# A change to a kernel

A Trainium2 kernel in raw Bass. Each change is traced through the code before it is run; then its result is given, and at the end why.

## The inputs

From the reference program:

~~~python
kernel_name = 'mk_xattn_ffn_d1_seqx_r8_339f2f'
~~~

The reference program's inputs, by name, type and shape:

~~~text
x: float32 [16, 56, 256]
ctx_2048: float32 [16, 1500, 256]
L0_xattn_q_w: float32 [256, 2048]
L0_xattn_q_b: float32 [2048]
L0_xattn_k_w: float32 [256, 2048]
L0_xattn_k_b: float32 [2048]
L0_xattn_v_w: float32 [256, 2048]
L0_xattn_v_b: float32 [2048]
L0_xattn_ki_w: float32 [256, 2048]
L0_xattn_ki_b: float32 [2048]
L0_xattn_vi_w: float32 [256, 2048]
L0_xattn_vi_b: float32 [2048]
L0_xattn_o_w: float32 [2048, 256]
L0_xattn_o_b: float32 [256]
L0_xattn_nq_s: float32 [2048]
L0_xattn_nkt_s: float32 [2048]
L0_xattn_nki_s: float32 [2048]
L0_ffn_router_w: float32 [32, 256]
L0_ffn_expert_bias: float32 [32]
L0_ffn_gate_w: float32 [32, 128, 256]
L0_ffn_up_w: float32 [32, 128, 256]
L0_ffn_down_w: float32 [32, 256, 128]
L0_ffn_shared_gate_w: float32 [128, 256]
L0_ffn_shared_up_w: float32 [128, 256]
L0_ffn_shared_down_w: float32 [256, 128]
~~~

## The kernel

This version passes the check below. Parts that the changes do not touch are left out, as marked.

~~~python
import concourse.bass as bass
from concourse import mybir
from contextlib import ExitStack
F32 = mybir.dt.float32
F32R = mybir.dt.float32r
ACT = mybir.ActivationFunctionType
ALU = mybir.AluOpType
ds = bass.ds
P = 128
B, S, DIM = 16, 56, 256
NC = DIM // P
N = B * S
H, D = 16, 128
INNER = H * D
N_IMG, L = 257, 1500
GB = 4
NG = B // GB
GN = GB * S
HS = H * S
HALF = HS // 2
IMG_TILES = -(-N_IMG // P)
TXT_TILES = -(-(L - N_IMG) // P)
# ... lines 23 to 28 stand in the diff
NTOK = N // TOK
EPS_RMS, EPS_LN = 1e-6, 1e-5
E, K_TOP, I = 32, 4, 128
ALPHA = 7.0
SMALL = {"qb": 0, "nq": 16, "kb": 32, "nk": 64, "vb": 96, "ob": 128, "end": 130}
STAGE_RING, CTX_RING, WRING = 3, 4, 4
RANK_RING = 4
SAFE_SCORE = 79.0
CREDIT = {"scores_done": UNITS, "av_done": UNITS, "exp_done": 2, "probs_split": 2, "sum_added": 2,
          "sum_split": 4, "stage_used": TILES, "u_text_copied": 2, "o_copied": 2, "w_low": WRING, "w_used": WRING, "y_done": WRING, "v_done": WRING, "q_copied": 2, "squares_summed": WRING,
          "q_scaled": 2, "u_copied": 2, "v_copied": WRING, "v_split": WRING, "q_split": WRING, "y_added": 1, "recip_ready": 1, "o_scaled": 1, "norm_summed": 1, "max_tile_done": 1, "judgement_read": 1, "sum_wide": 1, "max_scores": 1}
def slot(t, ring):
    return t % ring if t < TILES - 1 else ring
def rank_slot(t):
    s = int(t >= IMG_TILES)
    start, end = (0, IMG_TILES) if s == 0 else (IMG_TILES, TILES)
    mine = lambda k: 2 * s + (k - start) % 2
    return mine(t), (0, t - 2) if t - 2 >= start else (1, max(k for k in range(start, end) if mine(k) == mine(t)))
def before(t, ring):
    if t == TILES - 1:
        return 1, t
    if t >= ring:
        return 0, t - ring
    return 1, max(k for k in range(TILES - 1) if k % ring == t)
def layer_norm(nc, ctx, tag, xT, keep, banks):
    sem = lambda n: ctx.enter_context(nc.semaphore(f"{tag}_{n}"))
    sums, centred, squared, var, var_eps, rstd, rstd_wide, done = [
        sem(n) for n in ("sums", "centred", "squared", "var", "var_eps", "rstd", "rstd_wide", "done")]
# ... lines 57 to 60 left out
    def tensor(pe, ones, ident, meanwhile=(lambda: None, lambda: None)):
        for half in range(2):
# ... lines 63 to 82 left out
    def vector(dve, meanwhile=(lambda: None, lambda: None)):
# ... lines 84 to 97 left out
        for c in range(NC):
            nc.vector.tensor_tensor(keep(c), keep(c), wide, ALU.mult).then_inc(done, 1)
# ... lines 100 to 103 left out
def build(nc, xT_in, ctx_in, qw_in, kw_in, kwb_in, vw_in, small_in, router_in, bias_in, ffn_in, out):
    ctx = ExitStack()
    with ctx:
        def sb(name, shape, dt=F32, stack=ctx):
            return stack.enter_context(nc.sbuf_tensor(name, shape, dt))
        def sem(name, stack=ctx):
            return stack.enter_context(nc.semaphore(name))
        probs_dram = nc.dram_tensor("probs_by_expert", [E + 1, N], F32, kind="Internal").ap()
        psum = ctx.enter_context(nc.psum_tensor("psum", [P, 8, 512], F32))
        xT = sb("xT", [P, NC, N])
        ident = sb("ident", [P, P])
        ones = sb("ones", [P, P])
        minus_half = sb("minus_half", [P, 16])
        attn = ExitStack()
        with attn:
            small = sb("small", [P, SMALL["end"]], stack=attn)
            key_scale = sb("key_scale", [P, 2, H], stack=attn)
            bias_cols = sb("bias_cols", [P, H, 4], stack=attn)
            bias_high = sb("bias_high", [P, H, 4], F32R, attn)
            bias_low = sb("bias_low", [P, H, 4], F32R, attn)
            v_bias = sb("v_bias", [P, H], stack=attn)
            x_high = sb("x_high", [P, NC, N], F32R, attn)
            x_low = sb("x_low", [P, NC, N], F32R, attn)
            gram_high = sb("gram_high", [P, 2, NC, DIM], F32R, attn)
            gram_low = sb("gram_low", [P, 2, NC, DIM], F32R, attn)
            twice_wb = sb("twice_wb", [P, 2, DIM], stack=attn)
# ... lines 130 to 144 stand in the diff
        sem = lambda n: ctx.enter_context(nc.semaphore(n))
        KW = 4
        WB = DIM + 2
# ... lines 148 to 152 left out
        bb_ready, cols_ready, cols_wide = sem("bb_ready"), sem("cols_ready"), sem("cols_wide")
        GRAM = 3
# ... lines 155 to 160 stand in the diff
        gram_high_ready, gram_split = sem("gram_high_ready"), sem("gram_split")
        x_high_ready, x_split = sem("x_high_ready"), sem("x_split")
        ln_pe, ln_dve, ln_pool, ln_done = layer_norm(
# ... lines 164 to 177 left out
        @block.gpsimd
        def _(gp):
# ... lines 180 to 185 stand in the diff
            ln_pool(gp, minus_half)
        @block.tensor
        def _(pe):
            def gram(heads):
                for h in heads:
                    pe.wait_ge(kw_split, h + 1)
                    for s in range(2):
                        high, low = [x[:, h % 2, s * WB:(s + 1) * WB] for x in (kw_high, kw_low)]
                        for c in range(NC):
                            out, cols = psum[:, GRAM + s * NC + c, 0:WB], slice(c * P, (c + 1) * P)
# ... lines 196 to 209 left out
            nc.tensor.matmul(psum[:, 0, 0:2], ones[:, :], bb_cols[:, :], start=True, stop=True).then_inc(cols_wide, 1)
        @block.scalar
        def _(act):
            def split(heads):
                for h in heads:
                    act.wait_ge(kw_loaded[h % KW], 16 * (h // KW + 1))
                    if h >= 2:
                        act.wait_ge(kw_used, h - 1)
                    nc.scalar.activation(kw_high[:, h % 2, :], kw[:, h % KW, :], ACT.Copy).then_inc(kw_high_ready, 1)
# ... lines 219 to 222 left out
            for c in range(NC):
                act.wait_ge(ln_done, c + 1)
                nc.scalar.activation(x_high[:, c, :], xn[:, c, :], ACT.Copy).then_inc(x_high_ready, 1)
# ... lines 226 to 230 left out
        def _(dve):
            dve.wait_ge(const_ready, 1)
            nc.vector.tensor_copy(ones_r[:, :], ones[:, :])
            nc.vector.tensor_scalar(rank_w[:, :, :], ones[:, 0:1].to_broadcast([P, RANK_RING, P]), 0.0, None,
                                    ALU.mult).then_inc(scale_ready, 1)
            dve.wait_ge(scale_ready, 1)
            for s in range(2):
                for row in (32 * s, 64 + 32 * s):
                    nc.vector.tensor_copy(rank_w[row:row + 1, 2 * s:2 * s + 2, :],
                                          ones[row:row + 1, :].unsqueeze(1).to_broadcast([1, 2, P]))\
                        .then_inc(scale_ready, 1)
            dve.wait_ge(small_loaded, 16)
            for s in range(2):
                nc.vector.scalar_tensor_tensor(key_scale[:, s, :], nk[:, s, :], float(D) ** -0.5, nq, ALU.mult,
                                               ALU.mult).then_inc(scale_ready, 1)
            dve.wait_ge(scale_ready, 7)
            for s in range(2):
                for i in range(2):
                    nc.vector.tensor_tensor(bias_cols[:, :, s + 2 * i], kb[:, s, :], key_scale[:, s, :], ALU.mult)\
                        .then_inc(bias_ready, 1)
            nc.vector.tensor_tensor(v_bias[:, :], vb[:, 0, :], vb[:, 1, :], ALU.add).then_inc(scale_ready, 1)
            dve.wait_ge(bias_high_ready, 1)
            dve.wait_ge(bias_ready, 4)
            nc.vector.tensor_tensor(bias_low[:, :, :], bias_cols[:, :, :], bias_high[:, :, :].bitcast(F32),
                                    ALU.subtract).then_inc(bias_split, 1)
            for s in range(2):
# ... lines 257 to 269 stand in the diff
                nc.vector.tensor_tensor(x_low[:, c, :], xn[:, c, :], x_high[:, c, :].bitcast(F32), ALU.subtract)\
                    .then_inc(x_split, 1)
            split(range(9, H))
            dve.wait_ge(gram_high_ready, 1)
            nc.vector.tensor_copy(wb_cols[:, :], psum[:, GRAM:GRAM + 4, DIM]).then_inc(cols_ready, 1)
            nc.vector.tensor_tensor(gram_low[:, :, :, :].rearrange("p s c n -> p (s c) n"),
                                    psum[:, GRAM:GRAM + 4, 0:DIM],
                                    gram_high[:, :, :, :].bitcast(F32).rearrange("p s c n -> p (s c) n"),
                                    ALU.subtract).then_inc(gram_split, 1)
            dve.wait_ge(cols_wide, 1)
            nc.vector.tensor_scalar(twice_wb[:, :, :], psum[:, 1:3, 0:DIM], 2.0, None, ALU.mult).then_inc(gram_split, 1)
# ... lines 281 to 287 stand in the diff
        names = {}
        def sem(n):
            names[n] = ctx.enter_context(nc.semaphore(n))
            return names[n]
# ... lines 292 to 298 stand in the diff
        is_safe = sb("is_safe", [1, 1], mybir.dt.int32)
# ... lines 300 to 313 left out
        stage = sb("stage", [P, STAGE_RING + 1, 2 * DIM])
        q_square = stage[:, 2, 0:2 * GN].rearrange("p (a n) -> p a n", a=2)
        square_w_ring = stage[:, 3, 0:WRING * (1 + 2 * H)].rearrange("p (a n) -> p a n", a=WRING)
        c_high = sb("c_high", [P, CTX_RING + 1, 2 * DIM], F32R)
        c_low = sb("c_low", [P, CTX_RING + 1, 2 * DIM], F32R)
# ... lines 319 to 324 stand in the diff
        p_high = sb("p_high", [P, 2, HALF], F32R)
        p_low = sb("p_low", [P, 2, HALF], F32R)
        zeros = sb("zeros", [P, 1])
        p_sum = sb("p_sum", [P, 4, HALF])
        p_sum_high = sb("p_sum_high", [P, HALF], F32R)
        p_sum_low = sb("p_sum_low", [P, HALF], F32R)
        taken = lambda i, col, cols: shared[:, i, col:col + cols]
# ... lines 332 to 334 left out
        r_high, r_low = [[taken(i, 2 * WCOLS, RCOLS), taken(i, 2 * WCOLS + RCOLS, RCOLS), flat2(parts[:, :, :]),
                          taken(i, 2 * WCOLS + 2 * RCOLS, RCOLS)] for i, parts in enumerate((p_high, p_low))]
        ow_high, ow_low = [[taken(i, 2 * WCOLS + 3 * RCOLS, DIM), c[:, CTX_RING, 0:DIM], c[:, CTX_RING, DIM:2 * DIM],
                            sums[:, 0:DIM]] for i, (c, sums) in enumerate(((c_high, p_sum_high), (c_low, p_sum_low)))]
# ... lines 339 to 345 stand in the diff
        flat = q_raw[:, :, :].rearrange("p h n -> p (h n)")
# ... lines 347 to 351 left out
        inverse = p_low[:, 0, 0:2 * TILES].rearrange("p (t r) -> p t r", r=2)
        negative = p_low[:, 1, 0:2 * HS // P]
# ... lines 354 to 362 left out
        zeros_stored = sem("zeros_stored")
        ctx_high, ctx_low, ctx_twice, stage_used = sem("ctx_high"), sem("ctx_low"), sem("ctx_twice"), sem("stage_used")
        gram_done, norm_summed, key_norm = sem("gram_done"), sem("norm_summed"), sem("key_norm")
        u_high_ready, u_split = sem("u_high_ready"), sem("u_split")
        scores_done, exp_done, probs_split, av_done = (
            sem("scores_done"), sem("exp_done"), sem("probs_split"), sem("av_done"))
        sum_added, sum_high_ready, sum_split = sem("sum_added"), sem("sum_high_ready"), sem("sum_split")
        sum_wide, recip_ready, o_copied, o_scaled = sem("sum_wide"), sem("recip_ready"), sem("o_copied"), sem("o_scaled")
# ... lines 371 to 384 left out
        y_done, y_added = sem("y_done"), sem("y_added")
        block = ctx.enter_context(nc.Block())
        def last_unit_of_buffer(it, t):
            back, k = before(t, CTX_RING)
            return UNITS * (it - back) + 2 * k + 2 + CREDIT["av_done"]
        def w_index(g, phase, h):
            return 3 * H * g + H * phase + h
        def batches(eng, g, body, tail):
            body(GB * g, 0, False, True)
# ... lines 394 to 424 left out
        def _(sp):
            def load_tile(it, t):
                back, k = before(t, STAGE_RING)
                sp.wait_ge(stage_used, TILES * (it - back) + k + 1 + CREDIT["stage_used"])
                sp.dma_start(stage[:, slot(t, STAGE_RING), :], ctx_in[ds(TILES * it + t, 1), :, :]
                             .rearrange("a p n -> p (a n)")).then_inc(ctx_loaded[slot(t, STAGE_RING)], 16)
# ... lines 431 to 436 left out
            def load_rank(it, t):
                i, (back, k) = rank_slot(t)
                sp.wait_ge(scores_done, UNITS * (it - back) + 2 * k + 2 + CREDIT["scores_done"])
# ... lines 440 to 442 left out
            def maxima(it, bl):
# ... lines 444 to 455 left out
                for s in range(2):
                    for row in (32 * s + 1, 32 * s + 2):
                        sp.dma_start(rank_rows[row:row + 1, ds(bl, 1), :].rearrange("p a n -> p (a n)").bitcast(F32),
                                     negative_dram[ds(it, 1), 7 * s:7 * s + 7, :].rearrange("a k n -> a (k n)"))\
                            .then_inc(max_stored, 16)
            def no_maxima():
# ... lines 462 to 476 stand in the diff
                    for t in range(TILES):
                        load_tile(*ahead(GB * g + j, t + PREP))
# ... lines 479 to 482 left out
        def _(pe):
            pe.sem_inc(scores_done, CREDIT["scores_done"])
            pe.sem_inc(av_done, CREDIT["av_done"])
# ... lines 486 to 495 left out
            def queries(g):
# ... lines 497 to 499 left out
                def products(h, i, nth, last):
                    pe.wait_ge(w_low_ready, w_index(g, 0, h) + 1 + CREDIT["w_low"])
                    pe.wait_ge(q_copied, H * g + h - 1 + CREDIT["q_copied"])
                    for c in range(NC):
                        cols = slice(c * P, (c + 1) * P)
# ... lines 505 to 531 left out
            def absorb(g):
                def products(h, i, nth, last):
# ... lines 534 to 539 left out
                    for s in range(2):
                        for c in range(NC):
                            cols = slice(s * DIM + c * P, s * DIM + (c + 1) * P)
# ... lines 543 to 558 left out
            def scores(it, bl, u):
                t, half = divmod(u, 2)
                s, k = int(t >= IMG_TILES), slot(t, CTX_RING)
                cols = slice(half * HALF, (half + 1) * HALF)
                if t in (0, IMG_TILES):
                    pe.wait_ge(u_split, 4 * it + 2 * s + half + 1)
# ... lines 565 to 569 left out
                pe.wait_ge(exp_done, UNITS * it + u - 1 + CREDIT["exp_done"])
                out = psum[:, SC + half, 0:HALF]
                for c in range(NC):
                    w = slice(c * P, (c + 1) * P)
                    three(out, c_high[:, k, w], c_low[:, k, w], u_high[:, 2 * s + c, cols], u_low[:, 2 * s + c, cols],
                          c == 0, False)
                nc.tensor.matmul(out, rank_w[:, rank_slot(t)[0], :], rank_rows[:, ds(bl, 1), cols].rearrange("p a n -> p (a n)"),
                                 start=False, stop=True).then_inc(scores_done, 1)
# ... lines 578 to 587 stand in the diff
                                 p_high[0:n, half, :], p_low[0:n, half, :], first, last_tile)
                last.then_inc(av_done, 1)
            def sums(it, s, half):
# ... lines 591 to 593 left out
                nc.tensor.matmul(psum[:, SUM, 0:HALF], ones_r[:, :], p_sum_high[:, :], start=True, stop=False)
                nc.tensor.matmul(psum[:, SUM, 0:HALF], ones_r[:, :], p_sum_low[:, :], start=False, stop=True)\
# ... lines 596 to 619 left out
            def outputs(g):
                def values(h, i, nth, last):
# ... lines 622 to 624 left out
                    for k in range(4):
                        cols, r = slice(k * P, (k + 1) * P), slice(k * GN, (k + 1) * GN)
# ... lines 627 to 629 left out
                def project(h, i, nth, last):
                    pe.wait_ge(v_split, H * g + h + 1 + CREDIT["v_split"])
                    for c in range(NC):
                        cols = slice(c * P, (c + 1) * P)
# ... lines 634 to 640 left out
            def maxima(it, bl):
                pe.wait_ge(max_u_split, it + 1)
                for t in range(TILES):
# ... lines 644 to 650 left out
                    for half in range(2):
                        cols = slice(half * HALF, (half + 1) * HALF)
# ... lines 653 to 670 left out
            pe.wait_ge(start_ready, START_STEPS)
            for t in range(PREP - 1):
                gram(0, t)
            with pe.Fori(0, NG) as g:
                pe.wait_ge(y_added, g + CREDIT["y_added"])
                queries(g)
                absorb(g)
                pe.wait_ge(u_copied, H * (g + 1) + CREDIT["u_copied"])
# ... lines 679 to 685 stand in the diff
            act.sem_inc(exp_done, CREDIT["exp_done"])
            act.sem_inc(q_copied, CREDIT["q_copied"])
            act.sem_inc(u_copied, CREDIT["u_copied"])
            act.sem_inc(v_copied, CREDIT["v_copied"])
            act.sem_inc(o_copied, CREDIT["o_copied"])
            def copy(out, in_, **kw):
                return nc.scalar.activation(out, in_, ACT.Copy, **kw)
            def loaded(g, phase, i, nth):
                act.wait_ge(w_loaded[i], 16 * (3 * (H // WRING) * g + (H // WRING) * phase + nth + 1))
            def queries(g):
# ... lines 696 to 705 left out
                copy(q_rms_wide[:, :], psum[:, 2, 0:GN]).then_inc(q_wide_copied, 1)
            def absorb(g):
                def ready(h, i, nth, last):
                    loaded(g, 1, i, nth)
                    act.wait_ge(w_used, 2 * H * g + H + h - WRING + 1 + CREDIT["w_used"])
                    for s in range(2):
                        cols = slice(s * DIM, (s + 1) * DIM)
# ... lines 713 to 715 left out
                    copy(r_high[i][:, 0:GN], q_hat[:, i, :]).then_inc(q_high_ready, 1)
# ... lines 717 to 724 left out
            def prepare(it, t):
                k, st = slot(t, CTX_RING), slot(t, STAGE_RING)
                per = len([x for x in range(TILES) if slot(x, STAGE_RING) == st])
                nth = len([x for x in range(t) if slot(x, STAGE_RING) == st])
                act.wait_ge(ctx_loaded[st], 16 * (per * it + nth + 1))
                act.wait_ge(av_done, last_unit_of_buffer(it, t))
                copy(c_high[:, k, :], stage[:, st, :]).then_inc(ctx_high, 1)
            def split_u(it, bl, s, half):
                last = UNITS * (it - 1) + (2 * IMG_TILES if s == 0 else UNITS)
                act.wait_ge(scores_done, last + CREDIT["scores_done"])
                cols = slice(half * HALF, (half + 1) * HALF)
                copy(u_high[:, 2 * s:2 * s + 2, cols], rows_uo[:, ds(4 * bl + 2 * s, 2), cols])\
                    .then_inc(u_high_ready, 1)
            def exponentials(it, u):
                t, half = divmod(u, 2)
                act.wait_ge(scores_done, UNITS * it + u + 1 + CREDIT["scores_done"])
                if half == 0:
                    act.wait_ge(key_norm, TILES * it + t + 1)
                act.wait_ge(av_done, UNITS * it + u - 1 + CREDIT["av_done"])
# ... lines 744 to 763 stand in the diff
                        split_u(it, bl, 0, half)
                for step in range(UNITS):
# ... lines 766 to 769 left out
                    if step % 2 == 0:
# ... lines 771 to 778 stand in the diff
                for step in range(3):
                    carried(it, bl, step)
            def outputs(g):
                def ready(h, i, nth, last):
                    loaded(g, 2, i, nth)
                    act.wait_ge(v_done, H * g + h - WRING + 1 + CREDIT["v_done"])
                    copy(w_high[i], v_stage[:, i, 0:WCOLS]).then_inc(w_high_ready, 1)
                    act.wait_ge(o_scaled, 4 * GB * (g + 1) + CREDIT["o_scaled"])
                    uo = rows_uo[:, :, ds(h * S, S)].rearrange("p (b r) q -> p r b q", b=GB)
                    copy(r_high[i].rearrange("p (r b q) -> p r b q", r=4, b=GB), uo).then_inc(o_high_ready, 1)
                def take(h, i, nth, last):
                    act.wait_ge(v_done, H * g + h + 1 + CREDIT["v_done"])
                    act.wait_ge(v_split, H * g + h - WRING + 1 + CREDIT["v_split"])
                    nc.scalar.activation(v_out[:, i, :], psum[:, i, 0:GN], ACT.Identity,
                                         bias=v_bias[:, ds(h, 1)]).then_inc(v_copied, 1)
                heads(act, take, ready)
            def maxima(it, bl):
                act.wait_ge(max_scores, TILES * it + CREDIT["max_scores"])
                copy(u_high[:, :, :], rows_uo[:, ds(4 * bl, 4), :]).then_inc(max_u_high, 1)
                for t in range(TILES):
                    act.wait_ge(max_loaded, 16 * (TILES * it + t + 1))
                    act.wait_ge(max_scores, TILES * it + t + CREDIT["max_scores"])
                    copy(c_high[:, MAX_SLOT, :], stage[:, MAX_SLOT, :]).then_inc(max_high, 1)
# ... lines 802 to 817 left out
        def _(dve):
            dve.sem_inc(probs_split, CREDIT["probs_split"])
            dve.sem_inc(stage_used, CREDIT["stage_used"])
# ... lines 821 to 830 left out
            def sub(out, a, b):
                return nc.vector.tensor_tensor(out, a, b, ALU.subtract)
# ... lines 833 to 862 left out
            def judge(g):
# ... lines 864 to 866 left out
                dve.wait_ge(bound_step, BOUND_STEPS * g + 5)
# ... lines 868 to 893 left out
            def prepare(it, t):
                k, st, s, T = slot(t, CTX_RING), slot(t, STAGE_RING), int(t >= IMG_TILES), TILES * it + t
                dve.wait_ge(ctx_high, T + 1)
                sub(c_low[:, k, :], stage[:, st, :], c_high[:, k, :].bitcast(F32)).then_inc(ctx_low, 1)
                return T, k, st, s
            def norm_terms(it, t):
                k, st, s, T = slot(t, CTX_RING), slot(t, STAGE_RING), int(t >= IMG_TILES), TILES * it + t
                dve.wait_ge(ctx_low, T + 1)
                nat = slice(DIM, 2 * DIM)
# ... lines 903 to 908 stand in the diff
                return t % 2 if t < TILES - 1 else 0
            def norm(it, t):
                T = TILES * it + t
                dve.wait_ge(gram_done, T + 1)
                dve.wait_ge(stage_used, T + 1 + CREDIT["stage_used"])
                twice = c_twice[:, par_of(t), :]
                nc.vector.tensor_tensor_reduce(out=twice, in0=psum[:, GRAM, 0:DIM], in1=twice,
                                               scale=1.0 / INNER, scalar=key_lin[:, par_of(t):par_of(t) + 1],
                                               op0=ALU.mult, op1=ALU.add, accum_out=key_ms[:, t:t + 1])\
                    .then_inc(norm_summed, 1)
            def split_u(it, bl, s, half):
                dve.wait_ge(u_high_ready, 4 * it + 2 * s + half + 1)
# ... lines 921 to 930 stand in the diff
                dve.wait_ge(sum_added, UNITS * it + last + 1 + CREDIT["sum_added"])
# ... lines 932 to 934 left out
                sub(p_sum_low[:, :], p_sum[:, 2 * s + half, :], p_sum_high[:, :].bitcast(F32)).then_inc(sum_split, 1)
            def reciprocal(it, s, half, part):
                n = 4 * it + 2 * s + half
                cols = slice(part * (HALF // 2), (part + 1) * (HALF // 2))
# ... lines 939 to 941 left out
                r = nc.vector.reciprocal(recip[:, cols], psum[:, SUM, cols])
                if part == 1:
                    r.then_inc(recip_ready, 1)
# ... lines 945 to 951 stand in the diff
                    .then_inc(o_scaled, 1)
# ... lines 953 to 960 left out
            def body(it, bl, has_prev, has_next):
                if not has_prev:
                    for half in range(2):
# ... lines 964 to 972 stand in the diff
                        norm(*ahead(it, step // 2 + 1))
                        prepare(*ahead(it, step // 2 + PREP))
                    else:
                        norm_terms(*ahead(it, step // 2 + PREP))
                    if has_prev:
                        set_end(it - 1, bl - 1, 1, step - 1)
                    set_end(it, bl, 0, step - 8)
# ... lines 980 to 986 stand in the diff
                def ready(h, i, nth, last):
# ... lines 988 to 991 left out
                    uo = rows_uo[:, :, ds(h * S, S)].rearrange("p (b r) q -> p r b q", b=GB)
                    wide = lambda x: x.rearrange("p (r b q) -> p r b q", r=4, b=GB)
                    sub(wide(r_low[i]), uo, wide(r_high[i].bitcast(F32))).then_inc(o_split, 1)
                def take(h, i, nth, last):
# ... lines 996 to 1000 left out
                    sub(v_low[:, i % 2, :], v_out[:, i, :], v_high[:, i % 2, :].bitcast(F32)).then_inc(v_split, 1)
# ... lines 1002 to 1008 left out
            def maxima(it, bl):
                MAX_STEPS = 4
                dve.wait_ge(max_u_high, it + 1)
                sub(u_low[:, :, :], rows_uo[:, ds(4 * bl, 4), :], u_high[:, :, :].bitcast(F32)).then_inc(max_u_split, 1)
                nat = slice(DIM, 2 * DIM)
                for t in range(TILES):
# ... lines 1015 to 1023 left out
                    nc.vector.tensor_tensor(max_twice, stage[:, MAX_SLOT, nat], c_low[:, MAX_SLOT, nat].bitcast(F32),
                                            ALU.add).then_inc(max_terms, 1)
                    dve.wait_ge(max_terms, 2 * T + 2)
                    dve.wait_ge(max_scores, T + 1 + CREDIT["max_scores"])
                    nc.vector.tensor_tensor_reduce(out=max_twice, in0=psum[:, GRAM, 0:DIM], in1=max_twice,
                                                   scale=1.0 / INNER, scalar=max_lin[:, one], op0=ALU.mult,
                                                   op1=ALU.add, accum_out=max_ms[:, one]).then_inc(max_summed, 1)
                    dve.wait_ge(max_rooted, T + 1)
                    dve.wait_ge(max_tile_done, T + CREDIT["max_tile_done"])
                    for half in range(2):
                        run, src = max_run[0:n, 2 * s + half, :], psum[0:n, SC + half, 0:HALF]
# ... lines 1035 to 1040 left out
                nc.vector.tensor_tensor(max_inverse, max_ms, max_root, ALU.mult).then_inc(max_steps, 1)
# ... lines 1042 to 1044 left out
                sub(inverse[:, :, 1], max_inverse, inverse[:, :, 0].bitcast(F32)).then_inc(max_steps, 1)
# ... lines 1046 to 1050 left out
                nc.vector.tensor_scalar(negative, max_cols, -1.0, None, ALU.mult).then_inc(max_found, 1)
                dve.wait_ge(max_stored, 64 * (it + 1))
            def no_maxima():
# ... lines 1054 to 1056 left out
                dve.sem_inc(max_summed, GB * TILES)
                dve.sem_inc(max_tile_done, GB * TILES)
# ... lines 1059 to 1076 stand in the diff
                norm_terms(0, t)
                if t == 0:
# ... lines 1079 to 1087 left out
        def _(gp):
            gp.sem_inc(sum_added, CREDIT["sum_added"])
            gp.sem_inc(q_scaled, CREDIT["q_scaled"])
            gp.sem_inc(q_split, CREDIT["q_split"])
            def absorb(g):
                def scale(h, i, nth, last):
                    gp.wait_ge(q_wide_copied, g + 1)
                    gp.wait_ge(q_split, H * g + h - WRING + 1 + CREDIT["q_split"])
                    nc.gpsimd.tensor_tensor(q_hat[:, i, :], q_raw[:, ds(h, 1), :].rearrange("p a n -> p (a n)"),
                                            q_rms_wide[:, :], ALU.mult).then_inc(q_scaled, 1)
                def split(h, i, nth, last):
                    gp.wait_ge(q_high_ready, H * g + h + 1)
                    nc.gpsimd.tensor_tensor(r_low[i][:, 0:GN], q_hat[:, i, :], r_high[i][:, 0:GN].bitcast(F32),
                                            ALU.subtract).then_inc(q_split, 1)
                heads(gp, split, scale)
            def outputs(g):
                def split(h, i, nth, last):
                    gp.wait_ge(w_high_ready, 2 * H * g + H + h + 1)
                    nc.gpsimd.tensor_tensor(w_low[i], v_stage[:, i, 0:WCOLS], w_high[i].bitcast(F32), ALU.subtract)
                    gp.wait_ge(ow_high_ready, H * g + h + 1)
                    nc.gpsimd.tensor_tensor(ow_low[i], v_stage[:, i, WCOLS:VCOLS], ow_high[i].bitcast(F32),
                                            ALU.subtract).then_inc(w_low_ready, 1)
# ... lines 1110 to 1114 left out
            def add(it, u):
# ... lines 1116 to 1154 left out
def experts(nc, router_in, bias_in, ffn_in, out, probs_dram, psum, xT, ident, ones, minus_half):
    ctx = ExitStack()
    with ctx:
        sb = lambda n, s, dt=F32: ctx.enter_context(nc.sbuf_tensor(n, s, dt))
        sem = lambda n: ctx.enter_context(nc.semaphore(n))
        RT = N // P
# ... lines 1161 to 1164 left out
        x_high, x_low = sb("ffn_x_high", [P, NC, N], F32R), sb("ffn_x_low", [P, NC, N], F32R)
# ... lines 1166 to 1173 left out
        probs = sb("router_probs", [P, RT, E])
# ... lines 1175 to 1193 left out
        ln_pe, ln_dve, ln_pool, ln_done = layer_norm(
# ... lines 1195 to 1238 left out
        def _(pe):
# ... lines 1240 to 1259 left out
            def gate_up(k, j):
# ... lines 1261 to 1264 left out
                for m in range(2):
                    for c in range(NC):
                        cols = slice(m * DIM + c * P, m * DIM + (c + 1) * P)
# ... lines 1268 to 1271 left out
            def down(k, j, start, stop):
                i, half, v = j // 2, j % 2, 2 * RING * k + j
                pe.wait_ge(h_split, v + 1 + credit["h_split"])
                for c in range(NC):
                    cols = slice(2 * DIM + c * P, 2 * DIM + (c + 1) * P)
# ... lines 1277 to 1290 left out
        def _(act):
            copy = lambda out, in_: nc.scalar.activation(out, in_, ACT.Copy)
# ... lines 1293 to 1301 left out
            def split(e, i, k_loads):
                act.wait_ge(w_loaded[i], 16 * k_loads)
                act.wait_ge(down_done, 2 * (e - RING + 1) + credit["down_done"])
                copy(w_high[:, i, :], w_stage[:, i, :]).then_inc(w_high_ready, 1)
# ... lines 1306 to 1325 left out
        def _(dve):
# ... lines 1327 to 1385 left out
            def split(e, i):
                dve.wait_ge(w_high_ready, e + 1)
                V.tensor_tensor(w_low[:, i, :], w_stage[:, i, :], w_high[:, i, :].bitcast(F32), ALU.subtract)\
                    .then_inc(w_split, 1)
# ... lines 1390 to 1395 left out
            def multiply(v, half):
# ... lines 1397 to 1399 left out
                V.tensor_tensor(h[:, half, :], up[:, half, :], scaled_gate[:, half, :], ALU.mult).then_inc(h_ready, 1)
# ... lines 1401 to 1420 left out
            for c in range(NC):
                at = xT[:, c, :].rearrange("p (h n) -> p h n", h=2)
                acc = psum[:, DOWN:DOWN + 4, 0:HN].rearrange("p (h c) n -> p h c n", h=2)[:, :, c, :]
                V.tensor_tensor(at, at, acc, ALU.add).then_inc(out_ready, 1)
SOFTPLUS_STEPS = 20
ROUTER_STEPS = 33
def _layouts(a):
# ... lines 1428 to 1431 left out
    tiles = np.zeros((B, TILES, P, DIM), np.float32)
    start = 0
# ... lines 1434 to 1439 stand in the diff
    packed[:B * TILES, :, DIM:] = flat
# ... lines 1441 to 1473 left out
~~~

## The check

Each version is built for the chip and then run in the instruction-level simulator with its race detector on. The run must end, and the outputs must be finite and agree with the reference within bounds. A version can fail by a data race, a semaphore race, a deadlock, NaN or inf, wrong values, a read of memory that it has not written, or a refusal by the build. The simulator fills memory that was never written with NaN and refuses most reads of bytes that still belong to an earlier tile. The race detector takes semaphore waits and drains, with what follows from them, as order. Queue order serves between TensorE's matmuls and transposes, except in the row-tile case below; on another engine it does not order a compute instruction's write after an earlier compute instruction's read, whatever the distance. It also counts as data races, when nothing orders them, two engines on one PSUM bank and 32-partition quadrant, reads included; two matmuls from different row tiles of one tiling mode into one bank and quadrant; and two Pool instructions in which different Q7 cores both read or both write the same 16 partitions, the cores being counted from each operand's start partition. A wait on an engine's compute instruction covers its earlier compute instructions. Most reads of SBUF or PSUM bytes last written under another tensor's name are refused, padding included.

## Change 1, to the kernel above

~~~diff
--- before.py
+++ after.py
@@ -23,6 +23,8 @@
 TILES = IMG_TILES + TXT_TILES
 ROWS = [min(P, N_IMG - P * t) for t in range(IMG_TILES)] + \
        [min(P, L - N_IMG - P * t) for t in range(TXT_TILES)]
+LONE = IMG_TILES - 1
+assert ROWS[LONE] == 1
 PREP = 2
 UNITS = 2 * TILES
 TOK = 112
@@ -130,15 +132,16 @@
             bb_eps = sb("bb_eps", [P, 2], stack=attn)
             ones_r = sb("ones_r", [P, P], F32R, attn)
             rank_w = sb("rank_w", [P, RANK_RING, P], F32R, attn)
+            square_w = sb("square_w", [P, H, 1 + 2 * H], stack=attn)
             prologue(nc, xT_in, kwb_in, small_in, psum, xT, ident, ones, minus_half, small, key_scale, bias_cols,
                      bias_high, bias_low, v_bias, x_high, x_low, gram_high, gram_low, twice_wb, bb_eps, ones_r,
-                     rank_w)
+                     rank_w, square_w)
             attention(nc, ctx_in, qw_in, kw_in, vw_in, psum, xT, ident, ones, minus_half, small, key_scale,
                       bias_high, bias_low, v_bias, x_high, x_low, gram_high, gram_low, twice_wb, bb_eps, ones_r,
-                      rank_w)
+                      rank_w, square_w)
         experts(nc, router_in, bias_in, ffn_in, out, probs_dram, psum, xT, ident, ones, minus_half)
 def prologue(nc, xT_in, kwb_in, small_in, psum, xT, ident, ones, minus_half, small, key_scale, bias_cols, bias_high,
-             bias_low, v_bias, x_high, x_low, gram_high, gram_low, twice_wb, bb_eps, ones_r, rank_w):
+             bias_low, v_bias, x_high, x_low, gram_high, gram_low, twice_wb, bb_eps, ones_r, rank_w, square_w):
     ctx = ExitStack()
     with ctx:
         sb = lambda n, s, dt=F32: ctx.enter_context(nc.sbuf_tensor(n, s, dt))
@@ -155,6 +158,7 @@
         xn = sb("xn", [P, NC, N])
         x_loaded, small_loaded = sem("x_loaded"), sem("small_loaded")
         kw_loaded = [sem(f"kw_loaded{i}") for i in range(KW)]
+        square_w_zero, square_w_ready = sem("square_w_zero"), sem("square_w_ready")
         kw_used, const_ready, ident_ready = sem("kw_used"), sem("const_ready"), sem("ident_ready")
         scale_ready, bias_ready, bias_high_ready, bias_split = (
             sem("scale_ready"), sem("bias_ready"), sem("bias_high_ready"), sem("bias_split"))
@@ -180,6 +184,7 @@
             nc.gpsimd.memset(ident[:, :], 0.0).then_inc(ident_ready, 1)
             nc.gpsimd.memset(ones[:, :], 1.0).then_inc(const_ready, 1)
             nc.gpsimd.memset(minus_half[:, :], -0.5).then_inc(const_ready, 1)
+            nc.gpsimd.memset(square_w[:, :, :], 0.0).then_inc(square_w_zero, 1)
             gp.wait_ge(ident_ready, 1)
             nc.gpsimd.affine_select(out=ident[:, :], in_=ident[:, :], compare_op=ALU.not_equal, fill=1.0, base=0,
                                     pattern=[[-1, P]], channel_multiplier=1).then_inc(const_ready, 1)
@@ -257,13 +262,20 @@
                 nc.vector.tensor_tensor_reduce(out=bb_products[:, s, :], in0=kb[:, s, :], in1=kb[:, s, :], scale=1.0,
                                                scalar=0.0, op0=ALU.mult, op1=ALU.add, accum_out=bb_cols[:, s:s + 1])\
                     .then_inc(bb_ready, 1)
+            def square_weights():
+                dve.wait_ge(square_w_zero, 1)
+                dve.wait_ge(scale_ready, 7)
+                nc.vector.tensor_copy(square_w[:, :, 0], ones[:, 0:H]).then_inc(square_w_ready, 1)
+                for h in range(H):
+                    nc.vector.tensor_tensor(square_w[:, h, 1 + 2 * h:3 + 2 * h], key_scale[:, :, h], key_scale[:, :, h],
+                                            ALU.mult).then_inc(square_w_ready, 1)
             def split(heads):
                 for h in heads:
                     dve.wait_ge(kw_high_ready, h + 1)
                     nc.vector.tensor_tensor(kw_low[:, h % 2, :], kw[:, h % KW, :], kw_high[:, h % 2, :].bitcast(F32),
                                             ALU.subtract).then_inc(kw_split, 1)
             split(range(0, 2))
-            ln_dve(dve, (lambda: split(range(2, 4)), lambda: split(range(4, 7))))
+            ln_dve(dve, (lambda: split(range(2, 4)), lambda: (split(range(4, 7)), square_weights())))
             split(range(7, 9))
             for c in range(NC):
                 dve.wait_ge(x_high_ready, c + 1)
@@ -281,7 +293,7 @@
             nc.vector.tensor_scalar(bb_eps[:, :], psum[:, 0, 0:2], 1.0 / INNER, EPS_RMS, ALU.mult, ALU.add)\
                 .then_inc(gram_split, 1)
 def attention(nc, ctx_in, qw_in, kw_in, vw_in, psum, xT, ident, ones, minus_half, small, key_scale, bias_high,
-              bias_low, v_bias, x_high, x_low, gram_high, gram_low, twice_wb, bb_eps, ones_r, rank_w):
+              bias_low, v_bias, x_high, x_low, gram_high, gram_low, twice_wb, bb_eps, ones_r, rank_w, square_w):
     ctx = ExitStack()
     with ctx:
         sb = lambda n, s, dt=F32: ctx.enter_context(nc.sbuf_tensor(n, s, dt))
@@ -292,7 +304,6 @@
         rows_uo = sb("rows_uo", [P, GB * 4, HS])
         rank_rows = sb("rank_rows", [P, GB, HS], F32R)
         q_raw = sb("q_raw", [P, H, GN])
-        square_w = sb("square_w", [P, H, 1 + 2 * H])
         bound_sq = sb("bound_sq", [TOK, 2])
         bound_max = sb("bound_max", [TOK, 1])
         bound_row = sb("bound_row", [1, 1])
@@ -319,6 +330,7 @@
         c_twice = sb("c_twice", [P, 2, DIM])
         junk = sb("junk", [P, DIM], mybir.dt.bfloat16)
         key_lin = sb("key_lin", [P, 2])
+        lone_row = sb("lone_row", [P, NC])
         key_ms = sb("key_ms", [P, TILES])
         key_rms = sb("key_rms", [P, TILES])
         probs = sb("probs", [P, 2, HALF])
@@ -339,7 +351,7 @@
         bias_wide_high, bias_wide_low = [c[:, CTX_RING, :].rearrange("p (r a b) -> p r a b", r=WRING, a=4)
                                          for c in (c_high, c_low)]
         recip = sb("recip", [P, HALF])
-        BOUND_STEPS, START_STEPS = 5, 7
+        BOUND_STEPS, START_STEPS = 5, 4
         O, SC, GRAM, SUM = 0, 4, 6, 7
         inverse_dram = nc.dram_tensor("inverse_rms", [B * TILES, 2, P], F32, kind="Internal").ap()
         negative_dram = nc.dram_tensor("negative_maxima", [B, 2 * HS // P, P], F32, kind="Internal").ap()
@@ -462,15 +474,15 @@
                 sp.sem_inc(max_loaded, 16 * GB * TILES)
                 sp.sem_inc(max_listed, 32 * GB)
                 sp.sem_inc(max_stored, 64 * GB)
+            for t in range(PREP):
+                load_tile(0, t)
             sp.wait_ge(start_ready, START_STEPS)
             sp.dma_start(inverse_dram.rearrange("a r n -> (a r n)").rearrange("(p n) -> p n", p=P),
                          p_sum[:, :, :].rearrange("p a n -> p (a n)")[:, 0:B * TILES * 2]).then_inc(zeros_stored, 16)
-            for t in range(PREP):
-                load_tile(0, t)
-            sp.wait_ge(zeros_stored, 16)
             with sp.Fori(0, NG) as g:
                 load_weights(g, 0, qw_in, w_stage, DIM)
                 load_weights(g, 1, kw_in, w_stage, 2 * DIM)
+                sp.wait_ge(zeros_stored, 16)
                 where_unsafe(sp, g, maxima, no_maxima)
                 with sp.Fori(0, GB) as j:
                     load_rank(GB * g + j, 0)
@@ -578,10 +590,13 @@
             def average(it, u):
                 t, half = divmod(u, 2)
                 s, k, n = int(t >= IMG_TILES), slot(t, CTX_RING), ROWS[t]
+                if t == LONE:
+                    pe.sem_inc(av_done, 1)
+                    return
                 pe.wait_ge(probs_split, UNITS * it + u + 1 + CREDIT["probs_split"])
-                first, last_tile = t in (0, IMG_TILES), t in (IMG_TILES - 1, TILES - 1)
-                if first:
-                    pe.wait_ge(o_copied, 4 * it + 2 * s + half - 1 + CREDIT["o_copied"])
+                first, last_tile = t in (0, IMG_TILES), t in (LONE - 1, TILES - 1)
+                if t == 0:
+                    pe.wait_ge(o_copied, 2 * it + half - 1 + CREDIT["o_copied"])
                 for c in range(NC):
                     w = slice(DIM + c * P, DIM + (c + 1) * P)
                     last = three(psum[:, O + 2 * half + c, 0:HALF], c_high[0:n, k, w], c_low[0:n, k, w],
@@ -679,7 +694,7 @@
                 pe.wait_ge(u_text_copied, H * (g + 1) + CREDIT["u_text_copied"])
                 where_unsafe(pe, g, maxima, no_maxima)
                 batches(pe, g, body, tail)
-                pe.wait_ge(o_copied, 4 * GB * (g + 1) + CREDIT["o_copied"])
+                pe.wait_ge(o_copied, 2 * GB * (g + 1) + CREDIT["o_copied"])
                 outputs(g)
         @block.scalar
         def _(act):
@@ -744,20 +759,20 @@
                 act.wait_ge(probs_split, UNITS * it + u - 1 + CREDIT["probs_split"])
                 act.wait_ge(sum_added, UNITS * it + u - 1 + CREDIT["sum_added"])
                 src = psum[:, SC + half, 0:HALF]
-                nc.scalar.activation(p_high[:, half, :], src, ACT.Exp, scale=key_rms[:, t:t + 1])
+                if t != LONE:
+                    nc.scalar.activation(p_high[:, half, :], src, ACT.Exp, scale=key_rms[:, t:t + 1])
                 nc.scalar.activation(probs[:, half, :], src, ACT.Exp, scale=key_rms[:, t:t + 1]).then_inc(exp_done, 1)
-            def copy_o(it, bl, s, half):
-                last = 2 * (IMG_TILES if s == 0 else TILES) - 2 + half
-                act.wait_ge(av_done, UNITS * it + last + 1 + CREDIT["av_done"])
-                act.wait_ge(u_split, 4 * it + 2 * s + half + 1)
+            def copy_o(it, bl, half):
+                act.wait_ge(av_done, UNITS * it + UNITS - 2 + half + 1 + CREDIT["av_done"])
+                act.wait_ge(u_split, 4 * it + 2 + half + 1)
                 cols = slice(half * HALF, (half + 1) * HALF)
-                copy(rows_uo[:, ds(4 * bl + 2 * s, 2), cols], psum[:, O + 2 * half:O + 2 * half + 2, 0:HALF])\
+                copy(rows_uo[:, ds(4 * bl + 2, 2), cols], psum[:, O + 2 * half:O + 2 * half + 2, 0:HALF])\
                     .then_inc(o_copied, 1)
             def carried(it, bl, step):
                 if step == 0:
                     exponentials(it - 1, UNITS - 1)
                 if step in (1, 2):
-                    copy_o(it - 1, bl - 1, 1, step - 1)
+                    copy_o(it - 1, bl - 1, step - 1)
             def body(it, bl, has_prev, has_next):
                 if not has_prev:
                     for half in range(2):
@@ -771,8 +786,6 @@
                         prepare(*ahead(it, step // 2 + PREP))
                     if step in (1, 2):
                         split_u(it, bl, 1, step - 1)
-                    if step in (7, 8):
-                        copy_o(it, bl, 0, step - 7)
                     if has_next and step in (16, 18):
                         split_u(it + 1, bl + 1, 0, (step - 16) // 2)
             def tail(it, bl):
@@ -903,6 +916,8 @@
                 nc.vector.tensor_tensor_reduce(out=junk[:, :], in0=stage[:, st, nat], in1=twice_wb[:, s, :],
                                                scale=1.0 / INNER, scalar=bb_eps[:, s:s + 1], op0=ALU.mult,
                                                op1=ALU.add, accum_out=key_lin[:, par_of(t):par_of(t) + 1])
+                if t == LONE:
+                    nc.vector.tensor_copy(lone_row[:, :], stage[:, st, 0:DIM].rearrange("p (c n) -> p c n", c=NC)[:, :, 0])
                 nc.vector.tensor_tensor(c_twice[:, par_of(t), :], stage[:, st, nat], c_low[:, k, nat].bitcast(F32),
                                         ALU.add).then_inc(stage_used, 1)
             def par_of(t):
@@ -921,10 +936,20 @@
                 cols = slice(half * HALF, (half + 1) * HALF)
                 sub(u_low[:, 2 * s:2 * s + 2, cols], rows_uo[:, ds(4 * bl + 2 * s, 2), cols],
                     u_high[:, 2 * s:2 * s + 2, cols].bitcast(F32)).then_inc(u_split, 1)
-            def split_probs(it, u):
-                half = u % 2
+            def split_probs(it, bl, u):
+                t, half = divmod(u, 2)
                 dve.wait_ge(exp_done, UNITS * it + u + 1 + CREDIT["exp_done"])
-                sub(p_low[:, half, :], probs[:, half, :], p_high[:, half, :].bitcast(F32)).then_inc(probs_split, 1)
+                if t != LONE:
+                    sub(p_low[:, half, :], probs[:, half, :], p_high[:, half, :].bitcast(F32)).then_inc(probs_split, 1)
+                    return
+                dve.wait_ge(stage_used, TILES * it + t + 1 + CREDIT["stage_used"])
+                dve.wait_ge(av_done, UNITS * it + u - 1 + CREDIT["av_done"])
+                dve.wait_ge(u_split, 4 * it + half + 1)
+                for c in range(NC):
+                    last = nc.vector.scalar_tensor_tensor(
+                        rows_uo[:, ds(4 * bl + c, 1), half * HALF:(half + 1) * HALF].rearrange("p a n -> p (a n)"),
+                        probs[:, half, :], lone_row[:, c:c + 1], psum[:, O + 2 * half + c, 0:HALF], ALU.mult, ALU.add)
+                last.then_inc(probs_split, 1)
             def split_sum(it, s, half):
                 last = 2 * (IMG_TILES if s == 0 else TILES) - 2 + half
                 n = 4 * it + 2 * s + half
@@ -945,7 +970,10 @@
             def scale_o(it, bl, s, half):
                 n = 4 * it + 2 * s + half
                 dve.wait_ge(recip_ready, n + 1 + CREDIT["recip_ready"])
-                dve.wait_ge(o_copied, n + 1 + CREDIT["o_copied"])
+                if s == 0:
+                    dve.wait_ge(probs_split, UNITS * it + 2 * LONE + half + 1 + CREDIT["probs_split"])
+                else:
+                    dve.wait_ge(o_copied, 2 * it + half + 1 + CREDIT["o_copied"])
                 cols = slice(half * HALF, (half + 1) * HALF)
                 at = rows_uo[:, ds(4 * bl + 2 * s, 2), cols]
                 nc.vector.tensor_tensor(at, at, recip[:, :].unsqueeze(1).to_broadcast([P, 2, HALF]), ALU.mult)\
@@ -964,9 +992,9 @@
                         split_u(it, bl, 0, half)
                 for step in range(UNITS):
                     if has_prev and step == 0:
-                        split_probs(it - 1, UNITS - 1)
+                        split_probs(it - 1, bl - 1, UNITS - 1)
                     if step >= 1:
-                        split_probs(it, step - 1)
+                        split_probs(it, bl, step - 1)
                     if step in (1, 2):
                         split_u(it, bl, 1, step - 1)
                     if step % 2 == 0:
@@ -980,7 +1008,7 @@
                     if has_next and step in (16, 18):
                         split_u(it + 1, bl + 1, 0, (step - 16) // 2)
             def tail(it, bl):
-                split_probs(it - 1, UNITS - 1)
+                split_probs(it - 1, bl - 1, UNITS - 1)
                 for step in range(10):
                     set_end(it - 1, bl - 1, 1, step)
             def outputs(g):
@@ -1059,18 +1087,9 @@
                 dve.sem_inc(max_steps, 4 * GB)
                 dve.sem_inc(max_found, GB)
             nc.vector.memset(zeros[:, :], 0.0).then_inc(start_ready, 1)
-            dve.wait_ge(start_ready, 1)
             nc.vector.memset(p_sum[:, :, :], 0.0).then_inc(start_ready, 1)
             nc.vector.memset(key_ms[:, :], 0.0).then_inc(start_ready, 1)
             nc.vector.memset(key_lin[:, :], 0.0).then_inc(start_ready, 1)
-            nc.vector.memset(square_w[:, :, :], 0.0).then_inc(start_ready, 1)
-            dve.wait_ge(start_ready, 5)
-            nc.vector.memset(square_w[:, :, 0], 1.0).then_inc(start_ready, 1)
-            for h in range(H):
-                for s in range(2):
-                    last = nc.vector.tensor_tensor(square_w[:, h, 1 + 2 * h + s:2 + 2 * h + s], key_scale[:, s, h:h + 1],
-                                                   key_scale[:, s, h:h + 1], ALU.mult)
-            last.then_inc(start_ready, 1)
             dve.wait_ge(start_ready, START_STEPS)
             for t in range(PREP):
                 prepare(0, t)
@@ -1434,6 +1453,7 @@
     for t, n in enumerate(ROWS):
         tiles[:, t, :n] = context[:, start:start + n]
         start += n
+    tiles[:, LONE] = tiles[:, LONE, 0:1]
     packed = np.zeros((B * TILES + PREP, P, 2 * DIM), np.float32)
     flat = tiles.reshape(B * TILES, P, DIM)
     packed[:B * TILES, :, 0:DIM] = flat.reshape(-1, P, NC, P).transpose(0, 3, 2, 1).reshape(-1, P, DIM)
~~~

### Trace

1. Diff in order.
 - `LONE = IMG_TILES - 1` is added with an assert.
 - `square_w` moves to the `attn` stack and is passed down.
 - The prologue gains `square_w_zero` and `square_w_ready`, a Pool memset, and `square_weights()` inside the second `ln_dve` callback.
 - `lone_row [P, NC]` is added and START_STEPS goes from 7 to 4.
 - SP loads its first tiles earlier, and the `zeros_stored` wait moves into the loop.
 - `average` only increments `av_done` for LONE. The stop tile becomes `LONE - 1`, and `o_copied` counts 2 per batch.
 - ACT skips `p_high` for LONE, and `copy_o` handles text only.
 - `norm_terms` fills `lone_row`. `split_probs` folds the lone token into `rows_uo` from PSUM banks 0 to 3.
 - `scale_o` waits on `probs_split` when s is 0.
 - Memsets are removed from the start, and the host replicates the lone token.

2. Sizes. IMG_TILES is ceil(257/128) = 3 with rows 128, 128, 1. The text has 1243 rows, so 10 tiles. TILES = 13, UNITS = 26, LONE = 2, and the assert holds. The lone units are u = 4 and 5.

3. `square_w` in the prologue. Pool writes it, and DVE waits for `square_w_zero` 1. `scale_ready` 7 is one `rank_w` clear, four rows and two key scales, all before the call. Column 0 takes `ones[:, 0:H]`, a [P,16] operand. For h = 0 columns 1:3 take `key_scale[:, :, 0]` squared; for h = 15 columns 31:33 fit the width 33. The old code placed s at 1+2h+s, the same layout. The writes are disjoint and follow the memset by semaphore. Nothing waits on `square_w_ready`; the attention part starts after the prologue's block ends. The tensor keeps its name, and 2112 bytes only become live earlier.

4. Start. Four memsets give four increments of `start_ready`, which equals START_STEPS. The removed wait at 5 guarded only `square_w`. `p_sum` is still written before SP passes START_STEPS and stores zeros.

5. SP. `load_tile(0, 0)` has back 1, k = 9, so its wait is -13 + 9 + 1 + 13 = 10, met by the credit 13. It writes `stage` slot 0, which no memset touches. `load_weights` now precedes the `zeros_stored` wait. Would its destination overlap `p_sum`? The definition of `w_stage` is in left-out lines, so this is not decided here. `where_unsafe` and `load_rank`, which use the rank data, still follow the wait.

6. Meaning of the lone term. The host makes every row of tile 2 equal to its row 0. The first half of the packed layout is transposed: partition = feature within c, free = (c, token). So `lone_row[p, c]` is feature c*128+p of the token. Scores come out with key on the partitions, so `probs[:, half, :]` now holds the lone probability on all 128 partitions. Bank `O + 2*half + c` has feature on the partitions. Probability times scalar plus PSUM is exactly the missing K=1 product. The instruction has one PSUM tensor input and an SBUF output, which is legal for VectorE. Is the sum then 128 times too large? That depends on the left-out `add`; the old zero rows also had nonzero exponentials, so it had to limit rows already. `key_rms[:, 2]` comes from `accum_out` on all partitions.

7. `lone_row` order. It is written at `norm_terms(it, 2)`, step 1, ahead of the instruction that increments `stage_used`. `split_probs` waits for 13it + 3 + 13, which covers it. Its rewrite in the next batch follows two reads; `scale_o` waits for `probs_split` of both units on DVE, so those reads are ordered.

8. PSUM. Unit 4 waits for `av_done` 26it + 3 + 2, that is units 0 to 2; unit 2 is the last writer of banks 0 and 1. Unit 5 waits for 26it + 6, units 0 to 3; unit 3 is the last writer of banks 2 and 3. The next writer is unit 6, which waits for `probs_split` 26it + 9, units 0 to 6, so both lone reads are past. At t = 3 the removed `o_copied` wait is thus replaced. The stop flag falls on tile 1.

9. The bare `pe.sem_inc(av_done, 1)`. Can it arrive before unit 3's matmul increment, so that 26it + 6 is met by units 0, 1, 2 and 4? The Trainium skill's PSUM page says a sequencer-only increment waits for dispatch, not completion, so on silicon this needs separation. `scores` of a later unit waits for `exp_done`: scores(6) needs exp(4), whose `av_done` wait covers only units 0 to 2. That does not close unit 3. The order of `scores` and `average` in the PE body is left out, so how many score matmuls stand in between is not printed. The check takes PE queue order between TensorE instructions and lets a wait cover earlier ones; under that reading the increments stay in order. The suspicion stays open as the main risk.

10. `c_high` reuse. Slot 2 is rewritten for tile 6 after `av_done` for unit 5. That increment no longer proves scores(5) complete, but ACT has itself waited for `scores_done` of unit 5 in `exponentials(5)` before step 8. DVE's `c_low` follows `ctx_high`. Closed. `p_high` half 0 is rewritten at unit 6 after a count of units 0 to 4, and PE completes unit 2 before that.

11. `rows_uo`. DVE overwrites image rows of `half` after `u_split` 4it + half + 1, which follows ACT's `u_high_ready` and DVE's own low split. `scale_o` for s = 0 waits for `probs_split` 26it + 4 + half + 1 + 2, exactly the lone unit. Text rows are disjoint.

12. `o_copied`. Batch 1, half 0 waits for 2 + 0 - 1 + 2 = 3, one copy, which is half 0 of batch 0. Half 1 waits for 4. The group end waits for 8(g+1) + 2, two copies for each of four batches. `scale_o` for text waits for 2it + half + 3, its own copy. `copy_o` waits for unit 24 + half. The counts balance.

13. Deadlock. DVE at unit 5 needs PE unit 3, which needs `probs_split` 3, issued earlier on DVE. ACT at unit 6 needs `av_done` through unit 4, which PE gives freely. No cycle appears.

14. Weighing. No certain fault stands. The riskiest new access is DVE's read of banks 2 and 3 at unit 5, held by `dve.wait_ge(av_done, UNITS * it + u - 1 + ...)`. It depends on the bare increment staying behind unit 3's matmul. The forecast is a pass, with a semaphore race as the alternative.

Verdict before the run: it passes the check (chance of passing: 64 in 100).

### Result

The version failed with a semaphore race.

~~~text
SemaphoreRace: Activation (I-4953) waits for semaphore $173 av_done >= 30, which can be met by PE (I-2172) (incremented it to 30) and also by PE (I-2202) (incremented it to 31): on hardware the wait may pass after either.
~~~

## Trying a fix

Step 9 found this. The message's 30 is the credit 26 plus units 0 to 3 of `it` 0, and 31 adds the bare increment for unit 4. PE has to wait for its own `av_done` count before `pe.sem_inc(av_done, 1)`.

~~~diff
--- before.py
+++ after.py
@@ -592,4 +592,5 @@
                 s, k, n = int(t >= IMG_TILES), slot(t, CTX_RING), ROWS[t]
                 if t == LONE:
+                    pe.wait_ge(av_done, UNITS * it + u + CREDIT["av_done"])
                     pe.sem_inc(av_done, 1)
                     return
~~~

At unit 4 PE waits for 30, which unit 3's completed matmul supplies, so 31 cannot arrive first. Unit 5 waits for 31, already supplied by PE. Both awaited increments are issued earlier, so no cycle is added, and the totals stay equal. The same order covers DVE's reads of banks 2 and 3 and the reuse of `p_high`. The remaining risk is a second fault in left-out lines, such as the moved `zeros_stored` wait; a pass is likelier. Chance of passing: 85 in 100.

The patched version passed the check.

The pass confirms that ordering the bare increments removes the reported race; the patched version was not run on a chip. The patch cures the fault and keeps the change. PE now waits for unit 3's matmuls to complete before it goes on to later instructions. Unit 5's wait for 31 adds little, because unit 4's bare increment already supplies it; waiting at unit 4 alone would likely do, but no run tested that.

## Why change 1 failed

An increment that a wait did not count, but that could meet it instead of a counted one, is safe only when it is ordered after the wait or after the increments that the wait counted. By the Trainium skill's PSUM page, a sequencer-only increment waits for earlier instructions to be dispatched, not completed, so the bare one was not ordered after unit 3's matmul increment; and PE had waited for `exp_done` only up to unit 4, ahead of ACT's wait in unit 5, so it was not ordered after that wait either.

Before the change every unit signalled through `last.then_inc(av_done, 1)` on its own matmul, and matmuls complete in program order. A chip can be harmed: `split_probs` for unit 5 could read PSUM banks 2 and 3 while unit 3's matmuls still write them. `prepare` for tile 5 could also overwrite `c_high` slot 1 under those matmuls, if no other wait in the left-out order of the bodies holds it back.

The trace in hindsight. Step 9 found the place and cited the deciding rule, then set it aside: "a wait cover earlier ones; under that reading the increments stay in order". That clause concerns a wait on an engine instruction, and `pe.sem_inc` is not one. PE queue order between matmuls says nothing about it either. The waits on ACT and DVE for exactly unit 3's count made the race the likelier forecast, unless the left-out order of the PE body put the bare increment behind them.

Steps 8 and 9 also used a wrong constant. They wrote "26it + 3 + 2" and "26it + 6", but `CREDIT["av_done"]` is `UNITS`, so the waits are 26it + 29 and 26it + 30. The units that each wait is meant to count were right, but step 8 took unit 5's wait as proof that unit 3 had finished, and the bare increment of unit 4 could meet it instead.

Step 10 tested slot 2 for tile 6 and skipped slot 1 for tile 5, whose wait in batch 0 is also 30. Step 14's "No certain fault stands" was false: the race of step 9 stood.

To carry over. When a change replaces a matmul's `then_inc` with a bare `sem_inc` on the same semaphore, list every wait that counts an increment of an earlier matmul and does not count the bare one. The bare increment can meet such a wait too early unless it is ordered after that wait or after the completion of the matmuls that the wait counts.
